# A change to a kernel

A Trainium2 kernel in raw Bass. Each change is traced through the code before it is run; then its result is given, and at the end why.

## The inputs

From the reference program:

~~~python
kernel_name = 'mk_xattn_ffn_d1_seqx_r8_8b2222'
~~~

The reference program's inputs, by name, type and shape:

~~~text
x: float32 [8, 128, 128]
ctx_1024: float32 [8, 120, 128]
L0_xattn_Wq: float32 [128, 128]
L0_xattn_bq: float32 [128]
L0_xattn_Wk: float32 [128, 128]
L0_xattn_bk: float32 [128]
L0_xattn_Wv: float32 [128, 128]
L0_xattn_bv: float32 [128]
L0_ffn_gate_w: float32 [8, 128]
L0_ffn_w1: float32 [8, 512, 128]
L0_ffn_w2: float32 [8, 128, 512]
L0_ffn_w3: float32 [8, 512, 128]
~~~

## The kernel

This version passes the check below. Parts that the changes do not touch are left out, as marked.

~~~python
from contextlib import ExitStack
import concourse.bass as bass
from concourse import mybir
F32 = mybir.dt.float32
BF16 = mybir.dt.bfloat16
F32R = mybir.dt.float32r
I32 = mybir.dt.int32
U32 = mybir.dt.uint32
ALU = mybir.AluOpType
# ... lines 10 to 19 stand in the diff
    E = small.shape[1] - 3 * D - 2
    H = w1T.shape[1] // E
    HC = H // P
    assert S == P and D == P and E == 8 and 4 * P <= 512 and H == 512
    G, TG = 2, B // 2
    TOK = B * S
    K2 = 2
    EPS = 1e-5
# ... lines 28 to 36 stand in the diff
        def sem(name):
            return ctx.enter_context(nc.semaphore(name))
        bank = [ctx.enter_context(nc.psum_tensor(f"bank{i}", [P, 512], F32)) for i in range(8)]
        x_sb = sb("x_sb", [P, B, D])
        ctxT_sb = sb("ctxT_sb", [P, B, C])
# ... lines 42 to 47 left out
        w1_sb = sb("w1_sb", [P, E * H])
        w3_sb = sb("w3_sb", [P, E * H])
        w2_sb = sb("w2_sb", [P, E * H])
        w_hi = [sb(f"w{k}_hi", [P, E * H], F32R) for k in (1, 3)]
        w_lo = [sb(f"w{k}_lo", [P, E * H], F32R) for k in (1, 3)]
        ident = sb("ident", [P, P])
        before = sb("before", [P, P], BF16)
        ones = sb("ones", [P, P], BF16)
# ... lines 56 to 74 stand in the diff
        kT = sb("kT", [P, B, C])
# ... lines 76 to 88 stand in the diff
        vexp = sb("vexp", [P, B])
        vden = sb("vden", [P, B])
        oh = sb("oh", [P, K2, B, E])
# ... lines 92 to 97 stand in the diff
        ov_end = sb("ov_end", [P, E])
        ov_total = sb("ov_total", [P, 1], I32)
        ov_passed = sb("ov_passed", [P, NOV, E])
        ov_before = sb("ov_before", [P, NOV, E])
        ov_expert = sb("ov_expert", [P, NOV])
# ... lines 103 to 106 left out
        ov_cnt = sb("ov_cnt", [P, NOV])
        ov_left = sb("ov_left", [P, NOV])
# ... lines 109 to 131 stand in the diff
        ps_s = [ps_s, ps_rank]
# ... lines 133 to 139 stand in the diff
        s_w1, s_w3, s_w2 = sem("s_w1"), sem("s_w3"), sem("s_w2")
        s_raw = sem("s_raw")
        s_const = sem("s_const")
        s_ones, s_zero, s_warm = sem("s_ones"), sem("s_zero"), sem("s_warm")
        s_empty, s_filled = sem("s_empty"), sem("s_filled")
        s_stat, s_mv, s_eps, s_rstd, s_xb = (sem(n) for n in ("s_stat", "s_mv", "s_eps", "s_rstd", "s_xb"))
        s_xn, s_x2n, s_twin = sem("s_xn"), sem("s_x2n"), sem("s_twin")
        s_turn, s_xnT = sem("s_turn"), sem("s_xnT")
        s_q, s_qT, s_k, s_kT, s_v, s_vsb = (sem(n) for n in ("s_q", "s_qT", "s_k", "s_kT", "s_v", "s_vsb"))
        s_score, s_smax, s_nmax, s_probs, s_rsum = (
# ... lines 150 to 175 stand in the diff
        chunks = [(k, slice(e * H, (e + 1) * H)) for e in range(E) for k in range(2)]
        w13 = (w1_sb, w3_sb)
        block = ctx.enter_context(nc.Block())
        @block.sync
        def _(sp):
# ... lines 181 to 184 left out
            sp.dma_start(small_sb[:, :], small).then_inc(s_small, 16)
            sp.dma_start(ctxT_sb[:, :, :], cv).then_inc(s_ctx, 16)
            sp.dma_start(bv_sb[:, :], bv.rearrange("(o d) -> o d", o=1).broadcast_to([P, D])).then_inc(s_bv, 16)
            half = E * H // 2
            def weights(w_sb, w, s_w):
                for c in range(2):
# ... lines 191 to 222 stand in the diff
            nc.gpsimd.memset(before[:, :], 1.0).then_inc(s_raw, 1)
            nc.gpsimd.memset(minus_half[:, :], -0.5).then_inc(s_const, 1)
            pool.wait_ge(s_raw, 2)
            nc.gpsimd.affine_select(out=ident[:, :], in_=ident[:, :], compare_op=ALU.not_equal, fill=1.0,
# ... lines 227 to 235 stand in the diff
                pool.wait_ge(s_eps, k + 1)
                nc.gpsimd.tensor_tensor(grp(rstd[:, n], g), grp(vareps[:, n], g), minus_half[:, 0:TG],
                                        ALU.pow).then_inc(s_rstd, 1)
            rsqrt(0, 0)
# ... lines 240 to 292 stand in the diff
                act.wait_ge(s_k, g + 1)
                nc.scalar.activation(grp(kT, g), ps_k[:, 0:TG * C], ACT.Identity,
                                     bias=bk_sb[:, 0:1]).then_inc(s_kT, 1)
            def copy_v(g):
                act.wait_ge(s_v, g + 1)
                nc.scalar.activation(grp(v_sb, g), ps_v[0:C, :], ACT.Copy).then_inc(s_vsb, 1)
# ... lines 299 to 305 left out
            def softmax(g):
                act.wait_ge(s_nmax, g + 1)
                for t in range(g * TG, (g + 1) * TG):
                    k = t % TG
                    ins = nc.scalar.activation(probs[:, t, :], ps_s[g][:, k * C:(k + 1) * C], ACT.Exp,
# ... lines 311 to 316 left out
            def copy_x2nT(g):
                for h in range(2):
                    act.wait_ge(s_turn2, 2 * g + h + 1)
                    t, w = g * TG + h * TG // 2, TG // 2
                    nc.scalar.activation(x2nT[:, t:t + w], ps_x2n[h][:, 0:w * P],
                                         ACT.Copy).then_inc(s_x2nT, 1)
            def twin_rows(g):
# ... lines 324 to 329 stand in the diff
            def high_parts(lo, hi):
                for c in range(lo, hi):
                    k, cols = chunks[c]
                    act.wait_ge((s_w1, s_w3)[k], 32)
                    nc.scalar.activation(w_hi[k][:, cols], w13[k][:, cols], ACT.Copy).then_inc(s_whi, 1)
# ... lines 335 to 344 left out
            copy_pT(0)
            softmax(1)
# ... lines 347 to 370 stand in the diff
            def silu(j):
# ... lines 372 to 401 stand in the diff
                    if n:
                        dve.wait_ge(s_x1, t + 1)
                    ins = dve_.bn_stats(stats[:, n, t, :], src[:, t, :])
                ins.then_inc(s_stat, 1)
                dve.wait_ge(s_stat, k + 1)
                for t in range(g * TG, (g + 1) * TG):
                    ins = dve_.bn_aggr(meanvar[:, n, t, :], stats[:, n, t, :])
# ... lines 409 to 437 left out
            def link(ins):
                route[0] += 1
                ins.then_inc(s_route, 1)
                dve.wait_ge(s_route, route[0])
            def of(t, g):
                return t[:, :, g * TG:(g + 1) * TG]
            def top_two(g):
# ... lines 445 to 447 left out
                for t in range(g * TG, (g + 1) * TG):
                    ins = dve_.max(top[:, t, :], gate(t))
                link(ins)
                for t in range(g * TG, (g + 1) * TG):
                    ins = dve_.max_index(topi[:, t, :], top[:, t, :], gate(t))
# ... lines 453 to 457 left out
                dve_.tensor_tensor(grp(member, g), grp(oh[:, 0], g), grp(oh[:, 1], g), ALU.add).then_inc(s_mem, 1)
                dve_.tensor_tensor(grp(vdiff, g), grp(top, g)[:, :, 1], grp(top, g)[:, :, 0],
                                   ALU.subtract).then_inc(s_vd, 1)
            def pair_weights(g):
# ... lines 462 to 478 stand in the diff
                    dve.wait_ge(s_whi, c + 1)
                    dve_.tensor_tensor(w_lo[k][:, cols], w13[k][:, cols], w_hi[k][:, cols],
                                       ALU.subtract).then_inc(s_wlo, 1)
            dve.wait_ge(s_x[0], 16)
# ... lines 483 to 494 left out
            dve_.tensor_copy(grp(v_sb, 1), ps_v[0:C, :].rearrange("p (t d) -> p t d", t=TG)).then_inc(s_vsb, 1)
            residual(0)
            norm_stats(1, 0, x1)
            row_sum(1)
# ... lines 499 to 521 stand in the diff
                link(dve_.tensor_reduce(ov_expert[:, :], ov_passed[:, :, :], AX.X, ALU.add))
                link(dve_.tensor_tensor(ov_before[:, :, :], ov_passed[:, :, :],
                                        ov_n[:, :].unsqueeze(1).broadcast_to([P, NOV, E]), ALU.mult))
                link(dve_.tensor_reduce(ov_first[:, :], ov_before[:, :, :], AX.X, ALU.add))
                link(dve_.tensor_tensor(ov_k[:, :], iota_ov[:, :], ov_first[:, :], ALU.subtract))
                link(dve_.tensor_tensor(ov_is[:, :, :], iota_e[:, :].unsqueeze(1).broadcast_to([P, NOV, E]),
                                        ov_expert[:, :].unsqueeze(2).broadcast_to([P, NOV, E]), ALU.is_equal))
                link(dve_.tensor_tensor(ov_isn[:, :, :], ov_is[:, :, :],
                                        count[:, :].unsqueeze(1).broadcast_to([P, NOV, E]), ALU.mult))
                link(dve_.tensor_reduce(ov_cnt[:, :], ov_isn[:, :, :], AX.X, ALU.add))
                link(dve_.scalar_tensor_tensor(out=ov_left[:, :], in0=ov_k[:, :], scalar=float(-P), in1=ov_cnt[:, :],
                                               op0=ALU.mult, op1=ALU.add))
# ... lines 534 to 539 stand in the diff
                link(dve_.tensor_scalar(ov_expert[:, :], ov_expert[:, :], float(E - 1), None, ALU.min))
                link(dve_.tensor_scalar(ov_rowf[:, :], ov_expert[:, :], float(REG), float(CAP), ALU.mult, ALU.add))
                link(dve_.tensor_scalar(ov_colf[:, :], ov_expert[:, :], float(H), None, ALU.mult))
                link(dve_.tensor_scalar(ov_k[:, :], ov_k[:, :], float(OVT - 1), float(P), ALU.min, ALU.mult))
                link(dve_.tensor_tensor(ov_col[:, :, :], each(ov_colf),
                                        iota_hc[:, :].unsqueeze(1).broadcast_to([P, NOV, HC]), ALU.add))
                link(dve_.tensor_tensor(ov_rowf[:, :], ov_k[:, :], ov_rowf[:, :], ALU.add))
                link(dve_.scalar_tensor_tensor(out=ov_row[:, :, :], in0=each(ov_left), scalar=0.0, in1=each(ov_rowf),
# ... lines 548 to 566 stand in the diff
                                   ALU.subtract).then_inc(s_xgT, 1)
            def hidden(j):
                dve.wait_ge(s_sil, j + 1)
# ... lines 570 to 604 stand in the diff
                    pe.wait_ge(s_vsb, g)
                for t in range(g * TG, (g + 1) * TG):
                    k = t % TG
                    last = mm(ps_v[0:C, k * D:(k + 1) * D], ctxT_sb[:, t, :], wv_sb, start=True, stop=True)
                last.then_inc(s_v, 1)
            def turn_xn(g):
                for t in range(g * TG, (g + 1) * TG):
                    k = t % TG
                    pe.wait_ge(s_xn, t + 1)
                    last = nc.tensor.transpose(ps_xn[g][:, k * P:(k + 1) * P], xn[:, t, :], ident[:, :])
# ... lines 615 to 659 left out
            def count_before(g):
# ... lines 661 to 667 left out
                for t in range(tiles):
                    later = max(t + 1 - lo, 0)
                    last = mm(r[:, later:, :], ones[:, :],
# ... lines 671 to 673 left out
            def keep_busy(bank, n):
                for _ in range(n):
                    mm(bank[:, :], ones[:, :], ones[:, :].unsqueeze(1).broadcast_to([P, 4, P]),
                       start=True, stop=True)
            pe.wait_ge(s_ones, 1)
# ... lines 679 to 686 stand in the diff
            queries(0)
# ... lines 688 to 700 left out
            gates(0)
# ... lines 702 to 734 stand in the diff
                mm(ps[:, 0:CAP], w_lo[k][:, at], xT[:, 0, :], start=False, stop=False)
                return mm(ps[:, 0:CAP], w_hi[k][:, at], xT[:, 0, :], start=False, stop=True)
            def up(j):
                e, c = j // HC, j % HC
                at = slice(e * H + c * P, e * H + (c + 1) * P)
# ... lines 740 to 745 left out
                if j > 1:
                    pe.wait_ge(s_hid, j - 1)
                split_product(ps_b[j % 2], xgT[e % 2], 1, at).then_inc(s_b, 1)
            def down(j):
                e, c = j // HC, j % HC
                if c == 0 and e > 1:
# ... lines 752 to 783 stand in the diff
    from concourse.bass_utils import run_bass_kernel_spmd
    E, H, D = inputs["L0_ffn_w1"].shape
    P = 128
# ... lines 787 to 799 left out
    for name, a in arrays.items():
        a = np.ascontiguousarray(a)
# ... lines 802 to 808 stand in the diff
~~~

## The check

Each version is built for the chip and then run in the instruction-level simulator with its race detector on. The run must end, and the outputs must be finite and agree with the reference within bounds. A version can fail by a data race, a semaphore race, a deadlock, NaN or inf, wrong values, a read of memory that it has not written, or a refusal by the build. The simulator fills memory that was never written with NaN and refuses most reads of bytes that still belong to an earlier tile.

## Change 1, to the kernel above

~~~diff
--- before.py
+++ after.py
@@ -10,10 +10,10 @@
 ACT = mybir.ActivationFunctionType
 AX = mybir.AxisListType
 P = 128
-CAP = 320
-LANES = [min(P, CAP - at) for at in range(0, CAP, P)]
-KT = len(LANES)
-OV_AT = 1
+KT, L = 3, 96
+CAP = KT * L
+KP = 3
+NY = 4
 def build(nc, x, ctxT, small, bv, w1T, w3T, w2T, out):
     B, S, D = x.shape
     C = ctxT.shape[1] // B
@@ -28,9 +28,10 @@
     SCALE = float(D) ** -0.5
     OVT = -(-(TOK - CAP) // P)
     NOV = K2 * OVT
-    REG = CAP + OVT * P
-    DR = D + 2
-    expert_rows = nc.dram_tensor("expert_rows", [E * REG, DR], F32, kind="Internal").ap()
+    REG, AHEAD = CAP + OVT * P, P
+    DR = D + 1
+    expert_rows = nc.dram_tensor("expert_rows", [AHEAD + E * REG, DR], F32, kind="Internal").ap()
+    parts = nc.dram_tensor("parts", [K2 * TOK + E * CAP + P, D], F32, kind="Internal").ap()
     with ExitStack() as ctx:
         def sb(name, shape, dt=F32):
             return ctx.enter_context(nc.sbuf_tensor(name, shape, dt))
@@ -56,19 +57,18 @@
         region = sb("region", [P, E], BF16)
         iota_e = sb("iota_e", [P, E], I32)
         iota_ov = sb("iota_ov", [P, NOV], I32)
+        iota_step = sb("iota_step", [P, OVT], I32)
         iota_hc = sb("iota_hc", [P, HC], I32)
-        iota_step = sb("iota_step", [P, OVT], I32)
+        col_row = sb("col_row", [P, KT, L], I32)
         lane = sb("lane", [P, 1], I32)
         spare_id = sb("spare_id", [P, 1], I32)
         minus_half = sb("minus_half", [P, B])
         zeros8 = sb("zeros8", [P, E])
         warm = sb("warm", [P, 1])
-        empty_rows = sb("empty_rows", [P, KT, DR])
         stats = sb("stats", [P, 2, B, 6])
         meanvar = sb("meanvar", [P, 2, B, 2])
         vareps = sb("vareps", [P, 2, B])
         rstd = sb("rstd", [P, 2, B])
-        xb = sb("xb", [P, B, D])
         xn = sb("xn", [P, B, D])
         xnT = sb("xnT", [P, B, P])
         qT = sb("qT", [P, B, P])
@@ -76,13 +76,16 @@
         v_sb = sb("v_sb", [C, B, D])
         smax = sb("smax", [P, B])
         nmax = sb("nmax", [P, B])
-        probs = sb("probs", [P, B, C])
+        xb = x_sb
+        probs, pT, x2nT = xn[:, :, 0:C], xnT[0:C, :, :], qT
         psums = sb("psums", [P, B])
         rsum = sb("rsum", [P, B])
-        pT = sb("pT", [C, B, P])
         x1 = sb("x1", [P, B, D])
         tok = sb("tok", [P, K2, B, DR])
-        x2nT = sb("x2nT", [P, B, P])
+        wts = sb("wts", [P, K2, B])
+        x_hi = sb("x_hi", [P, B, D], F32R)
+        x_lo = sb("x_lo", [P, B, D], F32R)
+        onehot = sb("onehot", [P, B, CAP], F32R)
         top = sb("top", [P, B, 8])
         topi = sb("topi", [P, B, 8], U32)
         vdiff = sb("vdiff", [P, B])
@@ -92,6 +95,7 @@
         member = sb("member", [P, B + 1, E], BF16)
         pick = sb("pick", [P, K2, B, E])
         slot = sb("slot", [P, K2, B], U32)
+        pick_row = sb("pick_row", [P, B, E])
         count = sb("count", [P, E])
         ov_over = sb("ov_over", [P, E, OVT])
         ov_n = sb("ov_n", [P, E])
@@ -109,23 +113,29 @@
         ov_colf = sb("ov_colf", [P, NOV])
         ov_valid = sb("ov_valid", [P, NOV, HC])
         ov_spare = sb("ov_spare", [P, NOV, HC])
+        ov_mask = sb("ov_mask", [P, NOV, HC], I32)
+        ov_keep = sb("ov_keep", [P, NOV, HC])
         ov_rowf = sb("ov_rowf", [P, NOV])
         ov_row = sb("ov_row", [P, NOV, HC], I32)
         ov_col = sb("ov_col", [P, NOV, HC], I32)
-        xg = sb("xg", [P, E, KT, DR])
+        xg = sb("xg", [L, E, KT, DR])
         xgT = [sb(f"xgT{p}", [P, 2, CAP], F32R) for p in range(2)]
-        sil = [sb(f"sil{p}", [P, CAP]) for p in range(2)]
-        hT = [sb(f"hT{p}", [P, CAP]) for p in range(HC)]
-        yT = [sb(f"yT{p}", [P, CAP]) for p in range(2)]
-        y_sb = [xb[:, p * KT:(p + 1) * KT, :] for p in range(2)]
         def flat(t):
             return t[:, :, :].rearrange("p b d -> p (b d)")
-        ov_w = [xn[:, k, :] for k in range(3)]
-        ov_x = flat(xnT)[:, 0:DR]
-        ov_xT, ov_sil, ov_hT, ov_y = (qT[:, k, :] for k in range(4))
-        ov_num = sb("ov_num", [P, 1])
-        ov_rows, ov_cols, ov_valids, ov_spares = (flat(t) for t in (ov_row, ov_col, ov_valid, ov_spare))
+        hT = [flat(kT)[:, c * CAP:(c + 1) * CAP] for c in range(3)] + [flat(ctxT_sb)[:, 0:CAP]]
+        yT = [flat(ctxT_sb)[:, (p + 1) * CAP:(p + 2) * CAP] for p in range(2)]
+        sil = [flat(xn)[:, p * CAP:(p + 1) * CAP] for p in range(2)]
+        y_sb = [flat(qT)[:, p * KT * D:(p + 1) * KT * D] for p in range(2)]
+        y_sb += [flat(x_sb)[:, p * KT * D:(p + 1) * KT * D] for p in range(2)]
+        part = [w1_sb[:, c * B * D:(c + 1) * B * D].rearrange("p (b d) -> p b d", b=B) for c in range(K2)]
+        def ov_room(k, n=P):
+            return w3_sb[:, k * 2 * P:k * 2 * P + n]
+        ov_w = [ov_room(k) for k in range(3)]
+        ov_x, ov_xc = ov_room(3, DR), ov_room(4, DR)
+        ov_xT, ov_sil, ov_hT = (ov_room(k) for k in range(5, 8))
+        ov_y = sb("ov_y", [P, D])
         ov_id = sb("ov_id", [P, 1], U32)
+        ov_rows, ov_cols, ov_masks, ov_spares, ov_keeps = (flat(t) for t in (ov_row, ov_col, ov_mask, ov_spare, ov_keep))
         ps_turn, ps_q, ps_k, ps_v, ps_s, ps_pT, ps_av, ps_rank = bank
         ps_xn, ps_q = [ps_turn, ps_av], [ps_q, ps_pT]
         ps_gate = [ps_q[0], ps_k]
@@ -133,7 +143,7 @@
         ps_rank = [ps_pT, ps_rank]
         ps_x2n = [ps_turn, ps_v]
         ps_xT, ps_a, ps_b, ps_y, ps_yr = bank[0], [bank[1], bank[2]], [bank[4], bank[5]], [bank[3], bank[6]], bank[7]
-        ps_ovxT, ps_ova, ps_ovb, ps_ovy = (b[:, 0:P] for b in (ps_yr, ps_a[0], ps_b[0], ps_y[(OV_AT + 1) % 2]))
+        ps_ovxT, ps_ova, ps_ovb, ps_ovy = (b[:, 0:P] for b in (ps_xT, ps_a[0], ps_b[0], ps_y[0]))
         s_x = [sem(f"s_x_in{g}") for g in range(G)]
         s_small, s_bv = sem("s_small"), sem("s_bv")
         s_ctx = sem("s_ctx")
@@ -150,26 +160,34 @@
             sem(n) for n in ("s_score", "s_smax", "s_nmax", "s_probs", "s_rsum"))
         s_pTp, s_pT, s_av, s_x1 = (sem(n) for n in ("s_pTp", "s_pT", "s_av", "s_x1"))
         s_turn2, s_x2nT, s_gate = sem("s_turn2"), sem("s_x2nT"), sem("s_gate")
-        s_stored, s_spare = sem("s_stored"), sem("s_spare")
         s_vd, s_ve, s_pw = sem("s_vd"), sem("s_ve"), sem("s_pw")
         s_mem, s_rank, s_route, s_slot = sem("s_mem"), sem("s_rank"), sem("s_route"), sem("s_slot")
         s_ovtot, s_ovtab = sem("s_ovtot"), sem("s_ovtab")
         s_whi, s_wlo, s_xhi = (sem(n) for n in ("s_whi", "s_wlo", "s_xhi"))
+        s_x2hi, s_x2lo, s_pick, s_onehot, s_picked = (
+            sem(n) for n in ("s_x2hi", "s_x2lo", "s_pick", "s_onehot", "s_picked"))
         s_put = [sem(f"s_put{t}") for t in range(B)]
         s_xg = [sem(f"s_xg{e}") for e in range(E)]
-        s_xT, s_xgT, s_a, s_b, s_sil, s_hid, s_d, s_yT, s_yr, s_ysb, s_add = (
-            sem(n) for n in ("s_xT", "s_xgT", "s_a", "s_b", "s_sil", "s_hid", "s_d", "s_yT", "s_yr",
-                             "s_ysb", "s_add"))
-        s_ovload, s_ovt, s_ovxT, s_ova, s_ovsil, s_ovb, s_ovh, s_ovd, s_ovy, s_ovnum, s_ovid, s_ovgo, s_ovadd = (
-            sem(n) for n in ("s_ovload", "s_ovt", "s_ovxT", "s_ova", "s_ovsil", "s_ovb", "s_ovh", "s_ovd",
-                             "s_ovy", "s_ovnum", "s_ovid", "s_ovgo", "s_ovadd"))
+        s_xT, s_xgT, s_a, s_b, s_sil, s_hid, s_d, s_yT, s_yr, s_ysb = (
+            sem(n) for n in ("s_xT", "s_xgT", "s_a", "s_b", "s_sil", "s_hid", "s_d", "s_yT", "s_yr", "s_ysb"))
+        s_out = [sem(f"s_out{p}") for p in range(NY)]
+        s_landed = sem("s_landed")
+        s_part = [sem(f"s_part{g}") for g in range(G)]
+        s_half, s_sum = sem("s_half"), sem("s_sum")
+        s_stored = sem("s_stored")
+        s_ovload, s_ovclean, s_ovt, s_ovxT, s_ova, s_ovsil, s_ovb, s_ovh, s_ovd, s_ovy, s_ovid, s_ovgo, s_ovput = (
+            sem(n) for n in ("s_ovload", "s_ovclean", "s_ovt", "s_ovxT", "s_ova", "s_ovsil", "s_ovb", "s_ovh",
+                             "s_ovd", "s_ovy", "s_ovid", "s_ovgo", "s_ovput"))
+        s_ovzero = sem("s_ovzero")
         def grp(t, g):
             return t[:, g * TG:(g + 1) * TG]
-        KF = CAP // P
-        def pieces(e):
-            whole, rest = e * REG, e * REG + KF * P
-            return ((expert_rows[whole:rest, :].rearrange("(k p) r -> p k r", p=P), P, slice(0, KF)),
-                    (expert_rows[rest:whole + CAP, :], CAP - KF * P, KF))
+        def region_rows(e):
+            at = AHEAD + e * REG
+            return expert_rows[at:at + CAP, :].rearrange("(p k) r -> p k r", k=KT)
+        def part_rows(c, g):
+            at = (c * B + g * TG) * S
+            return parts[at:at + TG * S, :].rearrange("(b s) d -> s b d", s=S)
+        out_rows = out.rearrange("(b s) d -> s b d", s=S)
         def overflow_steps(eng):
             eng.wait_ge(s_ovtot, 1)
             return eng.value_load(ov_total[0:1, 0:1], min_val=0, max_val=NOV * HC)
@@ -191,32 +209,30 @@
                     sp.dma_start(w_sb[:, c * half:(c + 1) * half], w[:, c * half:(c + 1) * half]).then_inc(s_w, 16)
             weights(w1_sb, w1T, s_w1)
             weights(w3_sb, w3T, s_w3)
-            sp.wait_ge(s_empty, 2)
-            for e in range(E):
-                for rows, lanes, k in pieces(e):
-                    sp.dma_start(rows, empty_rows[0:lanes, k, :]).then_inc(s_filled, 16)
+            sp.wait_ge(s_empty, 3)
+            regions = expert_rows[AHEAD:, :].rearrange("(e r) d -> e r d", e=E)
+            sp.dma_start(regions[:, 0:CAP, :].rearrange("e (p k) d -> p e (k d)", k=KT),
+                         xg[:, :, :, :].rearrange("p e k d -> p e (k d)")).then_inc(s_filled, 16)
             weights(w2_sb, w2T, s_w2)
-            sp.wait_ge(s_x[0], 16)
-            sp.dma_start(out[TOK:TOK + KT * P, :].rearrange("(k p) d -> p k d", p=P),
-                         x_sb[:, 0:KT, :]).then_inc(s_spare, 16)
-            base_rows = out[0:TOK, :].rearrange("(b s) d -> s b d", s=S)
-            for g in range(G):
-                sp.wait_ge(s_x1, (g + 1) * TG)
-                sp.dma_start(grp(base_rows, g), grp(x1, g)).then_inc(s_stored, 16)
             for t in range(B):
                 sp.wait_ge(s_put[t], 16 * K2)
-            for e in range(E):
-                for rows, lanes, k in pieces(e):
-                    sp.dma_start(xg[0:lanes, e, k, :], rows).then_inc(s_xg[e], 16)
+            for e in (*range(KP, E), *range(KP)):
+                sp.dma_start(xg[:, e, :, :], region_rows(e)).then_inc(s_xg[e], 16)
             n = overflow_steps(sp)
             sp.wait_ge(s_ovtab, 1)
             with sp.Fori(0, n) as i:
                 sp.wait_ge(s_ovid, i + 1)
                 row = sp.value_load(ov_rows[0:1, bass.ds(i, 1)], min_val=0, max_val=E * REG - P)
                 col = sp.value_load(ov_cols[0:1, bass.ds(i, 1)], min_val=0, max_val=E * H - P)
-                sp.dma_start(ov_x[:, :], expert_rows[bass.ds(row, P), :]).then_inc(s_ovload, 16)
+                sp.dma_start(ov_x, expert_rows[AHEAD:, :][bass.ds(row, P), :]).then_inc(s_ovload, 16)
                 for k, w in enumerate((w1T, w3T, w2T)):
                     sp.dma_start(ov_w[k], w[:, bass.ds(col, P)]).then_inc(s_ovload, 16)
+            sp.wait_ge(s_landed, 1)
+            for c in range(K2):
+                sp.dma_start(grp(part[c], 0), part_rows(c, 0)).then_inc(s_part[0], 16)
+            sp.wait_ge(s_sum, 1)
+            sp.dma_start(grp(out_rows, 0), grp(x1, 0)).then_inc(s_stored, 16)
+            sp.wait_ge(s_stored, 32)
         @block.gpsimd
         def _(pool):
             nc.gpsimd.memset(ident[:, :], 0.0).then_inc(s_raw, 1)
@@ -227,9 +243,10 @@
                                     base=0, pattern=[[-1, P]], channel_multiplier=1).then_inc(s_const, 1)
             nc.gpsimd.affine_select(out=before[:, :], in_=before[:, :], compare_op=ALU.is_gt, fill=0.0,
                                     base=0, pattern=[[1, P]], channel_multiplier=-1).then_inc(s_const, 1)
-            pool.wait_ge(s_empty, 1)
-            nc.gpsimd.iota(empty_rows[:, :, D].bitcast(I32), pattern=[[P, KT]], base=TOK,
-                           channel_multiplier=1).then_inc(s_empty, 1)
+            nc.gpsimd.memset(xg[:, E // 2:, :, :], 0.0).then_inc(s_empty, 1)
+            pool.wait_ge(s_empty, 2)
+            nc.gpsimd.iota(xg[:, :, :, D].bitcast(I32), pattern=[[CAP, E], [1, KT]], base=K2 * TOK,
+                           channel_multiplier=KT).then_inc(s_empty, 1)
             def rsqrt(n, g):
                 k = n * G + g
                 pool.wait_ge(s_const, 1)
@@ -240,53 +257,49 @@
             rsqrt(0, 1)
             for t, pattern, b, m in ((iota_e[:, :], [[1, E]], 0, 0), (iota_ov[:, :], [[1, NOV]], 0, 0),
                                      (iota_step[:, :], [[P, OVT]], CAP, 0), (lane[:, :], [[0, 1]], 0, 1),
-                                     (spare_id[:, :], [[0, 1]], TOK, 1), (iota_hc[:, :], [[P, HC]], 0, 0),
+                                     (spare_id[:, :], [[0, 1]], K2 * TOK + E * CAP, 1), (iota_hc[:, :], [[P, HC]], 0, 0),
+                                     (col_row[:, :, :], [[1, KT], [KT, L]], 0, 0),
                                      (tok[:, 0, :, D].bitcast(I32), [[P, B]], 0, 1),
-                                     (tok[:, 1, :, D].bitcast(I32), [[P, B]], 0, 1)):
+                                     (tok[:, 1, :, D].bitcast(I32), [[P, B]], TOK, 1)):
                 nc.gpsimd.iota(t, pattern=pattern, base=b, channel_multiplier=m).then_inc(s_const, 1)
-            pool.wait_ge(s_const, 11)
-            nc.gpsimd.tensor_scalar(region[:, :], iota_e[:, :], REG / P, None, ALU.mult).then_inc(s_const, 1)
+            pool.wait_ge(s_const, 12)
+            nc.gpsimd.tensor_scalar(region[:, :], iota_e[:, :], REG / P, AHEAD / P, ALU.mult,
+                                    ALU.add).then_inc(s_const, 1)
             pool.wait_ge(s_bv, 16)
             for g in range(G):
-                pool.wait_ge(s_x[g], 16)
+                pool.wait_ge(s_xn, (g + 1) * TG)
                 nc.gpsimd.tensor_tensor(grp(xb, g), grp(x_sb, g), bv_sb[:, :].unsqueeze(1).broadcast_to([P, TG, D]),
                                         ALU.add).then_inc(s_xb, 1)
             rsqrt(1, 0)
             rsqrt(1, 1)
-            pool.wait_ge(s_filled, 32 * E)
+            pool.wait_ge(s_filled, 16)
             for g in range(G):
                 pool.wait_ge(s_slot, g + 1)
-                pool.wait_ge(s_pw, 3 * (g + 1))
                 pool.wait_ge(s_twin, g + 1)
                 for t in range(g * TG, (g + 1) * TG):
                     for c in range(K2):
                         nc.gpsimd.indirect_dma_start(
                             expert_rows[:, :], bass.IndirectOffsetOnAxis(ap=slot[:, c, t:t + 1], axis=0),
                             tok[:, c, t, :], None).then_inc(s_put[t], 16)
-            def overflow():
-                with pool.Fori(0, n) as i:
-                    pool.wait_ge(s_ovy, i + 1)
-                    pool.sem_inc(s_ovgo, 1)
+            for e in range(E):
+                pool.wait_ge(s_xg[e], 16)
+                pool.wait_ge(s_ysb, e + 1)
+                for k in range(KT):
                     nc.gpsimd.indirect_dma_start(
-                        out[:, :], bass.IndirectOffsetOnAxis(ap=ov_id[:, 0:1], axis=0), ov_y, None,
-                        compute_op=ALU.add).then_inc(s_ovadd, 16)
-                    pool.wait_ge(s_ovadd, 16 * i + 16)
-                    pool.sem_inc(s_ovid, 1)
+                        parts[:, :], bass.IndirectOffsetOnAxis(ap=xg[:, e, k, D:D + 1].bitcast(U32), axis=0),
+                        y_sb[e % NY][0:L, k * D:(k + 1) * D], None).then_inc(s_out[e % NY], 16)
             n = overflow_steps(pool)
-            pool.wait_ge(s_spare, 16)
-            pool.wait_ge(s_stored, 32)
-            for e in range(E):
-                if e:
-                    pool.wait_ge(s_add, 16 * KT * e)
-                if e == OV_AT:
-                    overflow()
-                for k in range(KT):
-                    pool.wait_ge(s_ysb, KT * e + k + 1)
-                    m = LANES[k]
-                    nc.gpsimd.indirect_dma_start(
-                        out[:, :], bass.IndirectOffsetOnAxis(ap=xg[0:m, e, k, D:D + 1].bitcast(U32), axis=0),
-                        y_sb[e % 2][0:m, k, :], None, compute_op=ALU.add).then_inc(s_add, 16)
-            pool.wait_ge(s_add, 16 * KT * E)
+            with pool.Fori(0, n) as i:
+                pool.wait_ge(s_ovy, i + 1)
+                pool.sem_inc(s_ovgo, 1)
+                nc.gpsimd.indirect_dma_start(
+                    parts[:, :], bass.IndirectOffsetOnAxis(ap=ov_id[:, 0:1], axis=0), ov_y[:, :],
+                    None).then_inc(s_ovput, 16)
+                pool.wait_ge(s_ovput, 16 * i + 16)
+                pool.sem_inc(s_ovid, 1)
+            for p in range(NY):
+                pool.wait_ge(s_out[p], 16 * KT * E // NY)
+            pool.sem_inc(s_landed, 1)
         @block.scalar
         def _(act):
             def copy_kT(g):
@@ -324,6 +337,9 @@
                 act.wait_ge(s_x2n, (g + 1) * TG)
                 nc.scalar.activation(grp(tok[:, 1], g)[:, :, 0:D], grp(tok[:, 0], g)[:, :, 0:D],
                                      ACT.Copy).then_inc(s_twin, 1)
+            def high_rows(g):
+                act.wait_ge(s_x2n, (g + 1) * TG)
+                nc.scalar.activation(grp(x_hi, g), grp(tok[:, 0], g)[:, :, 0:D], ACT.Copy).then_inc(s_x2hi, 1)
             def exp_of_difference(g):
                 act.wait_ge(s_vd, g + 1)
                 nc.scalar.activation(grp(vexp, g), grp(vdiff, g), ACT.Exp).then_inc(s_ve, 1)
@@ -347,24 +363,22 @@
             copy_pT(1)
             high_parts(0, 6)
             copy_x2nT(0)
+            high_rows(0)
             twin_rows(0)
             copy_x2nT(1)
             twin_rows(1)
+            high_rows(1)
+            high_parts(6, 10)
             exp_of_difference(0)
-            high_parts(6, 12)
             exp_of_difference(1)
-            high_parts(12, 16)
+            high_parts(10, 16)
             act.wait_ge(s_warm, 1)
             nc.scalar.activation(warm[:, :], zeros8[:, 0:1], ACT.Silu).then_inc(s_warm, 1)
-            n = overflow_steps(act)
-            def overflow():
-                with act.Fori(0, n) as i:
-                    act.wait_ge(s_ovt, i + 1)
-                    nc.scalar.activation(ov_xT, ps_ovxT, ACT.Copy).then_inc(s_ovxT, 1)
-                    act.wait_ge(s_ova, i + 1)
-                    nc.scalar.activation(ov_sil, ps_ova, ACT.Silu).then_inc(s_ovsil, 1)
             def copy_xgT(e):
-                act.wait_ge(s_xT, e + 1)
+                if e < KP:
+                    act.wait_ge(s_picked, B * (e + 1))
+                else:
+                    act.wait_ge(s_xT, e - KP + 1)
                 if e > 1:
                     act.wait_ge(s_b, HC * (e - 1))
                 nc.scalar.activation(xgT[e % 2][:, 0, :], ps_xT[:, 0:CAP], ACT.Copy).then_inc(s_xhi, 1)
@@ -372,30 +386,49 @@
                 act.wait_ge(s_a, j + 1)
                 if j > 1:
                     act.wait_ge(s_hid, j - 1)
-                nc.scalar.activation(sil[j % 2][:, :], ps_a[j % 2][:, 0:CAP], ACT.Silu).then_inc(s_sil, 1)
+                nc.scalar.activation(sil[j % 2], ps_a[j % 2][:, 0:CAP], ACT.Silu).then_inc(s_sil, 1)
             def copy_yT(e):
                 act.wait_ge(s_d, HC * (e + 1))
                 if e > 1:
                     act.wait_ge(s_yr, e - 1)
-                nc.scalar.activation(yT[e % 2][:, :], ps_y[e % 2][:, 0:CAP], ACT.Copy).then_inc(s_yT, 1)
+                nc.scalar.activation(yT[e % 2], ps_y[e % 2][:, 0:CAP], ACT.Copy).then_inc(s_yT, 1)
+            def copy_rows(e):
+                act.wait_ge(s_yr, e + 1)
+                if e >= NY:
+                    act.wait_ge(s_out[e % NY], 16 * KT * (e // NY))
+                nc.scalar.activation(y_sb[e % NY][0:L, :], ps_yr[0:L, 0:KT * D], ACT.Copy).then_inc(s_ysb, 1)
             copy_xgT(0)
             for e in range(E):
-                if e == OV_AT + 1:
-                    overflow()
                 for c in range(HC):
                     silu(HC * e + c)
                     if c == 1 and e:
                         copy_yT(e - 1)
-                    if c == 2 and e + 1 < E:
+                    if c == 2 and e + 1 < E and e + 1 >= KP:
                         copy_xgT(e + 1)
+                    if c == 3 and e + 1 < KP:
+                        copy_xgT(e + 1)
+                if e:
+                    copy_rows(e - 1)
             copy_yT(E - 1)
+            n = overflow_steps(act)
+            copy_rows(E - 1)
+            with act.Fori(0, n) as i:
+                act.wait_ge(s_ovt, i + 1)
+                nc.scalar.activation(ov_xT, ps_ovxT, ACT.Copy).then_inc(s_ovxT, 1)
+                act.wait_ge(s_ova, i + 1)
+                nc.scalar.activation(ov_sil, ps_ova, ACT.Silu).then_inc(s_ovsil, 1)
+            act.wait_ge(s_landed, 1)
+            for c in range(K2):
+                act.dma_start(grp(part[c], 1), part_rows(c, 1)).then_inc(s_part[1], 16)
+            act.wait_ge(s_sum, 2)
+            act.dma_start(grp(out_rows, 1), grp(x1, 1)).then_inc(s_stored, 16)
         @block.vector
         def _(dve):
             dve_ = nc.vector
             dve_.memset(ones[:, :], 1.0).then_inc(s_ones, 1)
             dve_.memset(member[:, B, :], 0.0).then_inc(s_zero, 1)
             dve_.memset(zeros8[:, :], 0.0).then_inc(s_zero, 1)
-            dve_.memset(empty_rows[:, :, :], 0.0).then_inc(s_empty, 1)
+            dve_.memset(xg[:, 0:E // 2, :, :], 0.0).then_inc(s_empty, 1)
             def norm_stats(n, g, src):
                 k = n * G + g
                 for t in range(g * TG, (g + 1) * TG):
@@ -462,17 +495,27 @@
                 dve.wait_ge(s_ve, g + 1)
                 dve_.tensor_scalar(grp(vden, g), grp(vexp, g), 1.0, None, ALU.add).then_inc(s_pw, 1)
                 dve.wait_ge(s_pw, 3 * g + 1)
-                dve_.reciprocal(grp(tok[:, 0], g)[:, :, D + 1], grp(vden, g)).then_inc(s_pw, 1)
+                dve_.reciprocal(grp(wts[:, 0], g), grp(vden, g)).then_inc(s_pw, 1)
                 dve.wait_ge(s_pw, 3 * g + 2)
-                dve_.tensor_tensor(grp(tok[:, 1], g)[:, :, D + 1], grp(vexp, g), grp(tok[:, 0], g)[:, :, D + 1],
-                                   ALU.mult).then_inc(s_pw, 1)
+                dve_.tensor_tensor(grp(wts[:, 1], g), grp(vexp, g), grp(wts[:, 0], g), ALU.mult).then_inc(s_pw, 1)
             def slots(g):
                 dve.wait_ge(s_rank, g + 1)
                 r = ps_rank[g][:, 0:TG * E].unsqueeze(1).broadcast_to([P, K2, TG * E])
                 link(dve_.tensor_tensor(of(pick, g).rearrange("p c t e -> p c (t e)"), r,
                                         of(oh, g).rearrange("p c t e -> p c (t e)"), ALU.mult))
-                with nc.allow_low_precision("whole numbers below 8192"):
+                with nc.allow_low_precision("whole numbers below 8704"):
                     dve_.tensor_reduce(of(slot, g), of(pick, g), AX.X, ALU.add).then_inc(s_slot, 1)
+                dve_.tensor_tensor(grp(pick_row, g), grp(pick[:, 0], g), grp(pick[:, 1], g), ALU.add).then_inc(s_pick, 1)
+            def low_rows(g):
+                dve.wait_ge(s_x2hi, g + 1)
+                dve_.tensor_tensor(grp(x_lo, g), grp(tok[:, 0], g)[:, :, 0:D], grp(x_hi, g),
+                                   ALU.subtract).then_inc(s_x2lo, 1)
+            def one_hots(e, lo, hi):
+                for t in range(lo, hi):
+                    if e:
+                        dve.wait_ge(s_picked, B * (e - 1) + t + 1)
+                    dve_.tensor_scalar(onehot[:, t, :], flat(col_row), float(AHEAD + e * REG), pick_row[:, t, e:e + 1],
+                                       ALU.add, ALU.is_equal).then_inc(s_onehot, 1)
             def low_parts(lo, hi):
                 for c in range(lo, hi):
                     k, cols = chunks[c]
@@ -499,23 +542,26 @@
             residual(1)
             normalise(1, 0, x1, tok[:, 0], s_x2n)
             norm_stats(1, 1, x1)
+            low_rows(0)
             normalise(1, 1, x1, tok[:, 0], s_x2n)
-            dve.wait_ge(s_const, 11)
+            dve.wait_ge(s_const, 13)
             top_two(0)
-            pair_weights(0)
             slots(0)
             top_two(1)
-            pair_weights(1)
             slots(1)
-            link(dve_.tensor_copy(count[:, :], ps_rank[1][:, TG * E:(TG + 1) * E]))
-            link(dve_.tensor_tensor(ov_over[:, :, :], count[:, :].unsqueeze(2).broadcast_to([P, E, OVT]),
-                                    iota_step[:, :].unsqueeze(1).broadcast_to([P, E, OVT]), ALU.is_gt))
-            link(dve_.tensor_reduce(ov_n[:, :], ov_over[:, :, :], AX.X, ALU.add))
-            link(dve_.tensor_tensor_scan(ov_end[:, :], ov_n[:, :], zeros8[:, :], 0.0, ALU.add, ALU.add))
-            dve_.tensor_scalar(ov_total[:, :], ov_end[:, E - 1:E], float(HC), None, ALU.mult).then_inc(s_ovtot, 1)
-            low_parts(0, 4)
+            dve.wait_ge(s_pick, 2)
+            one_hots(0, 0, B)
+            low_rows(1)
+            low_parts(0, 2)
             def each(t):
                 return t[:, :].unsqueeze(2).broadcast_to([P, NOV, HC])
+            def overflow_count():
+                link(dve_.tensor_copy(count[:, :], ps_rank[1][:, TG * E:(TG + 1) * E]))
+                link(dve_.tensor_tensor(ov_over[:, :, :], count[:, :].unsqueeze(2).broadcast_to([P, E, OVT]),
+                                        iota_step[:, :].unsqueeze(1).broadcast_to([P, E, OVT]), ALU.is_gt))
+                link(dve_.tensor_reduce(ov_n[:, :], ov_over[:, :, :], AX.X, ALU.add))
+                link(dve_.tensor_tensor_scan(ov_end[:, :], ov_n[:, :], zeros8[:, :], 0.0, ALU.add, ALU.add))
+                dve_.tensor_scalar(ov_total[:, :], ov_end[:, E - 1:E], float(HC), None, ALU.mult).then_inc(s_ovtot, 1)
             def overflow_table():
                 link(dve_.tensor_tensor(ov_passed[:, :, :], ov_end[:, :].unsqueeze(1).broadcast_to([P, NOV, E]),
                                         iota_ov[:, :].unsqueeze(2).broadcast_to([P, NOV, E]), ALU.is_le))
@@ -534,6 +580,9 @@
                 link(dve_.tensor_scalar(ov_left[:, :], ov_left[:, :], float(-CAP), None, ALU.add))
                 every_lane = lane[:, :].unsqueeze(2).broadcast_to([P, NOV, HC])
                 link(dve_.tensor_tensor(ov_valid[:, :, :], each(ov_left), every_lane, ALU.is_gt))
+                link(dve_.tensor_scalar(ov_mask[:, :, :], ov_valid[:, :, :], -1.0, None, ALU.mult))
+                link(dve_.tensor_scalar(ov_keep[:, :, :], iota_hc[:, :].unsqueeze(1).broadcast_to([P, NOV, HC]), 0.0,
+                                        None, ALU.is_gt))
                 link(dve_.tensor_tensor(ov_spare[:, :, :], each(ov_left), every_lane, ALU.is_le))
                 link(dve_.tensor_tensor(ov_spare[:, :, :], ov_spare[:, :, :],
                                         spare_id[:, :].unsqueeze(2).broadcast_to([P, NOV, HC]), ALU.mult))
@@ -548,19 +597,6 @@
                                                op0=ALU.is_gt, op1=ALU.mult))
                 dve.sem_inc(s_ovid, 1)
                 dve.sem_inc(s_ovtab, 1)
-            n = overflow_steps(dve)
-            def overflow():
-                with dve.Fori(0, n) as i:
-                    dve.wait_ge(s_ovload, 64 * i + 64)
-                    dve_.tensor_tensor(ov_num[:, :], ov_x[:, D:D + 1].bitcast(I32), ov_valids[:, bass.ds(i, 1)],
-                                       ALU.mult).then_inc(s_ovnum, 1)
-                    dve.wait_ge(s_ovnum, i + 1)
-                    dve_.tensor_tensor(ov_id[:, :], ov_num[:, :], ov_spares[:, bass.ds(i, 1)], ALU.add)
-                    dve.wait_ge(s_ovb, i + 1)
-                    dve.wait_ge(s_ovsil, i + 1)
-                    dve_.tensor_tensor(ov_hT, ps_ovb, ov_sil, ALU.mult).then_inc(s_ovh, 1)
-                    dve.wait_ge(s_ovd, i + 1)
-                    dve_.tensor_scalar(ov_y, ps_ovy, ov_x[:, D + 1:D + 2], None, ALU.mult).then_inc(s_ovy, 1)
             def low_xgT(e):
                 dve.wait_ge(s_xhi, e + 1)
                 dve_.tensor_tensor(xgT[e % 2][:, 1, :], ps_xT[:, 0:CAP], xgT[e % 2][:, 0, :],
@@ -570,35 +606,65 @@
                 dve.wait_ge(s_b, j + 1)
                 if j >= HC:
                     dve.wait_ge(s_d, j - HC + 1)
-                dve_.tensor_tensor(hT[j % HC][:, :], ps_b[j % 2][:, 0:CAP], sil[j % 2][:, :],
+                dve_.tensor_tensor(hT[j % HC], ps_b[j % 2][:, 0:CAP], sil[j % 2],
                                    ALU.mult).then_inc(s_hid, 1)
-            def weigh(e):
-                dve.wait_ge(s_yr, e + 1)
-                if e > 1:
-                    dve.wait_ge(s_add, 16 * KT * (e - 1))
-                for k, m in enumerate(LANES):
-                    dve_.tensor_scalar(y_sb[e % 2][0:m, k, :], ps_yr[0:m, k * D:(k + 1) * D],
-                                       xg[0:m, e, k, D + 1:D + 2], None, ALU.mult).then_inc(s_ysb, 1)
-            overflow_table()
             low_xgT(0)
             for e in range(E):
-                if e == OV_AT + 1:
-                    overflow()
                 for c in range(HC):
                     hidden(HC * e + c)
-                    if c == 2 and e + 1 < E:
-                        low_xgT(e + 1)
-                if e:
-                    weigh(e - 1)
-                if e + 2 < E:
-                    low_parts(2 * (e + 2), 2 * (e + 3))
-            weigh(E - 1)
+                    if e + 1 < KP:
+                        one_hots(e + 1, *((0, 3), (3, 6), (6, B), (B, B))[c])
+                        if c == 0:
+                            low_parts(2 * e + 2, 2 * e + 3)
+                        if c == 2:
+                            low_parts(2 * e + 3, 2 * e + 4)
+                        if c == 3:
+                            low_xgT(e + 1)
+                    elif e + 1 < E:
+                        if c < 2:
+                            low_parts(2 * e + 2 + c, 2 * e + 3 + c)
+                        if c == 2:
+                            low_xgT(e + 1)
+                if e == 0:
+                    overflow_count()
+                if e == E - 4:
+                    overflow_table()
+                if e == E - 3:
+                    pair_weights(0)
+                    pair_weights(1)
+                    dve_.memset(ov_y[:, :], 0.0).then_inc(s_ovzero, 1)
+            n = overflow_steps(dve)
+            dve.wait_ge(s_ovzero, 1)
+            with dve.Fori(0, n) as i:
+                dve.wait_ge(s_ovload, 64 * i + 64)
+                dve_.tensor_tensor(ov_xc.bitcast(I32), ov_x.bitcast(I32), ov_masks[:, bass.ds(i, 1)].broadcast_to([P, DR]),
+                                   ALU.bitwise_and).then_inc(s_ovclean, 1)
+                dve.wait_ge(s_ovclean, i + 1)
+                dve_.tensor_tensor(ov_id[:, :], ov_xc[:, D:D + 1].bitcast(I32), ov_spares[:, bass.ds(i, 1)], ALU.add)
+                dve.wait_ge(s_ovb, i + 1)
+                dve.wait_ge(s_ovsil, i + 1)
+                dve_.tensor_tensor(ov_hT, ps_ovb, ov_sil, ALU.mult).then_inc(s_ovh, 1)
+                dve.wait_ge(s_ovd, i + 1)
+                dve_.scalar_tensor_tensor(out=ov_y[:, :], in0=ov_y[:, :], scalar=ov_keeps[:, bass.ds(i, 1)], in1=ps_ovy,
+                                          op0=ALU.mult, op1=ALU.add).then_inc(s_ovy, 1)
+            for g in range(G):
+                dve.wait_ge(s_part[g], 16 * K2)
+                for c in range(K2):
+                    for t in range(g * TG, (g + 1) * TG):
+                        ins = dve_.scalar_tensor_tensor(out=x1[:, t, :], in0=part[c][:, t, :], scalar=wts[:, c, t:t + 1],
+                                                        in1=x1[:, t, :], op0=ALU.mult, op1=ALU.add)
+                    ins.then_inc((s_half, s_sum)[c], 1)
+                    if c == 0:
+                        dve.wait_ge(s_half, g + 1)
         @block.tensor
         def _(pe):
             mm = nc.tensor.matmul
             def keys(g):
                 if g:
                     pe.wait_ge(s_kT, g)
+                else:
+                    pe.wait_ge(s_small, 16)
+                    pe.wait_ge(s_ctx, 16)
                 mm(ps_k[:, 0:TG * C], wk_sb, grp(ctxT_sb, g), start=True, stop=True).then_inc(s_k, 1)
             def values(g):
                 if g:
@@ -679,8 +745,6 @@
             for i in range(8):
                 keep_busy(bank[i], 2)
             pe.wait_ge(s_const, 3)
-            pe.wait_ge(s_small, 16)
-            pe.wait_ge(s_ctx, 16)
             turn_xn(0)
             keys(0)
             turn_xn(1)
@@ -702,33 +766,30 @@
             turn_x2n(1)
             gates(1)
             pe.wait_ge(s_zero, 1)
-            pe.wait_ge(s_const, 12)
+            pe.wait_ge(s_const, 13)
             pe.wait_ge(s_pT, 2)
             count_before(0)
             keep_busy(ps_av, 4)
             count_before(1)
-            for t in range(B):
-                pe.wait_ge(s_put[t], 16 * K2)
-                keep_busy(ps_av, 5)
-            n = overflow_steps(pe)
-            def overflow():
-                pe.wait_ge(s_ysb, KT * OV_AT)
-                pe.wait_ge(s_yT, OV_AT)
-                pe.wait_ge(s_hid, HC * (OV_AT + 1))
-                with pe.Fori(0, n) as i:
-                    pe.wait_ge(s_ovload, 64 * i + 64)
-                    nc.tensor.transpose(ps_ovxT, ov_x[:, 0:D], ident[:, :]).then_inc(s_ovt, 1)
-                    pe.wait_ge(s_ovxT, i + 1)
-                    mm(ps_ova, ov_w[0], ov_xT, start=True, stop=True).then_inc(s_ova, 1)
-                    mm(ps_ovb, ov_w[1], ov_xT, start=True, stop=True).then_inc(s_ovb, 1)
-                    pe.wait_ge(s_ovh, i + 1)
-                    mm(ps_ovy, ov_w[2], ov_hT, start=True, stop=True).then_inc(s_ovd, 1)
-            def turn_rows(e):
-                pe.wait_ge(s_xg[e], 32)
+            keep_busy(ps_av, 6)
+            def pick_tokens(e):
                 if e:
                     pe.wait_ge(s_xgT, e)
-                for k, m in enumerate(LANES):
-                    last = nc.tensor.transpose(ps_xT[:, k * P:k * P + m], xg[0:m, e, k, 0:D], ident[0:m, 0:m])
+                for t in range(B):
+                    pe.wait_ge(s_onehot, B * e + t + 1)
+                    if t % TG == 0:
+                        pe.wait_ge(s_x2hi, t // TG + 1)
+                    mm(ps_xT[:, 0:CAP], x_hi[:, t, :], onehot[:, t, :], start=(t == 0), stop=False)
+                for t in range(B):
+                    if t % TG == 0:
+                        pe.wait_ge(s_x2lo, t // TG + 1)
+                    mm(ps_xT[:, 0:CAP], x_lo[:, t, :], onehot[:, t, :], start=False,
+                       stop=(t == B - 1)).then_inc(s_picked, 1)
+            def turn_rows(e):
+                pe.wait_ge(s_xg[e], 16)
+                pe.wait_ge(s_xgT, e)
+                for k in range(KT):
+                    last = nc.tensor.transpose(ps_xT[:, k * L:(k + 1) * L], xg[:, e, k, 0:D], ident[0:L, 0:L])
                 last.then_inc(s_xT, 1)
             def split_product(ps, xT, k, at):
                 mm(ps[:, 0:CAP], w_hi[k][:, at], xT[:, 1, :], start=True, stop=False)
@@ -752,32 +813,44 @@
                     pe.wait_ge(s_yT, e - 1)
                 pe.wait_ge(s_hid, j + 1)
                 at = slice(e * H + c * D, e * H + (c + 1) * D)
-                mm(ps_y[e % 2][:, 0:CAP], w2_sb[:, at], hT[c][:, :], start=(c == 0),
+                mm(ps_y[e % 2][:, 0:CAP], w2_sb[:, at], hT[c], start=(c == 0),
                    stop=(c == HC - 1)).then_inc(s_d, 1)
             def turn_out(e):
                 pe.wait_ge(s_yT, e + 1)
                 if e:
-                    pe.wait_ge(s_ysb, KT * e)
-                for k, m in enumerate(LANES):
-                    last = nc.tensor.transpose(ps_yr[0:m, k * P:k * P + D], yT[e % 2][:, k * P:k * P + m],
+                    pe.wait_ge(s_ysb, e)
+                for k in range(KT):
+                    last = nc.tensor.transpose(ps_yr[0:L, k * D:(k + 1) * D], yT[e % 2][:, k * L:(k + 1) * L],
                                                ident[:, :])
                 last.then_inc(s_yr, 1)
+            pick_tokens(0)
             pe.wait_ge(s_w2, 32)
-            turn_rows(0)
             for j in range(E * HC):
                 e, c = j // HC, j % HC
-                if j == HC * (OV_AT + 1):
-                    overflow()
                 up(j)
-                if j > 1:
+                if j > 1 and not (c == 0 and 0 < e < KP):
                     down(j - 2)
-                if c == 2 and e + 1 < E:
+                if c == 2 and e + 1 < E and e + 1 >= KP:
                     turn_rows(e + 1)
+                if c == 3 and e + 1 < KP:
+                    pick_tokens(e + 1)
+                    down(j - 1)
                 if c == 3 and e:
                     turn_out(e - 1)
             down(E * HC - 2)
             down(E * HC - 1)
+            n = overflow_steps(pe)
             turn_out(E - 1)
+            pe.wait_ge(s_xgT, E)
+            pe.wait_ge(s_yT, E - 1)
+            with pe.Fori(0, n) as i:
+                pe.wait_ge(s_ovclean, i + 1)
+                nc.tensor.transpose(ps_ovxT, ov_xc[:, 0:D], ident[:, :]).then_inc(s_ovt, 1)
+                pe.wait_ge(s_ovxT, i + 1)
+                mm(ps_ova, ov_w[0], ov_xT, start=True, stop=True).then_inc(s_ova, 1)
+                mm(ps_ovb, ov_w[1], ov_xT, start=True, stop=True).then_inc(s_ovb, 1)
+                pe.wait_ge(s_ovh, i + 1)
+                mm(ps_ovy, ov_hT, ov_w[2], start=True, stop=True).then_inc(s_ovd, 1)
 def kernel(**inputs):
     import numpy as np
     import concourse.bacc as bacc
@@ -802,7 +875,7 @@
         feeds[f"in_{name}"] = a
         args.append(nc.dram_tensor(f"in_{name}", a.shape, mybir.dt.from_np(a.dtype), kind="ExternalInput").ap())
     tokens = inputs["x"].shape[0] * inputs["x"].shape[1]
-    res = nc.dram_tensor("out_rows", (tokens + KT * P, D), F32, kind="ExternalOutput").ap()
+    res = nc.dram_tensor("out_rows", (tokens, D), F32, kind="ExternalOutput").ap()
     build(nc, *args, res)
     r = run_bass_kernel_spmd(nc, [feeds], core_ids=[0])
-    return r.results[0]["out_rows"][:tokens].reshape(inputs["x"].shape)
+    return r.results[0]["out_rows"].reshape(inputs["x"].shape)
~~~

### Trace

1. Diff in order.
- Constants: CAP 320→288 (KT=3, L=96), KP=3, NY=4.
- DRAM: `expert_rows` gains AHEAD=128 rows and DR drops to 129. `parts` is new, with K2*TOK+E*CAP+P rows.
- SBUF: `xb`, `probs`, `pT`, `x2nT`, `hT`, `yT`, `sil`, `y_sb`, `part` and the `ov_*` rooms become aliases. `x_hi`, `x_lo`, `onehot`, `wts`, `pick_row` and `col_row` are new.
- PSUM: overflow moves to banks 0, 1, 4, 3.
- Semaphores: s_x2hi, s_x2lo, s_pick, s_onehot, s_picked, s_out, s_landed, s_part, s_half, s_sum, s_ovclean, s_ovput, s_ovzero.
- SP: one fill DMA, loads of experts 3..7 then 0..2, overflow, then final loads and store.
- Pool: `xg` fill and ids, in-place `xb`, scatters to `parts`.
- ACT: `high_rows`, `copy_rows`, group 1's final DMAs.
- DVE: `one_hots`, `low_rows`, later overflow and weights, final sum.
- PE: `pick_tokens` for experts 0..2, `turn_rows` for 3..7, overflow last.
- Host: the result has only token rows.

2. Sizes. The one-hot split `(0, 3), (3, 6), (6, B)` and four 128-column tiles per bank fit B=8, so TOK=1024, OVT=6, NOV=12, REG=1056. `region` is 8.25e+1, at most 58.75 = 235/4, exact in bf16's eight bits. Slots stay below 128+8448=8576, under 8704. Three 288-column pieces (864) must fit in B*C; `ctx_1024` is [8, 120, 128], so C=120 makes 960. `y_sb` needs 768 of 1024, `part` 2048 of 4096. New `onehot` (9216 B) and `x_hi`/`x_lo` (8192 B) replace several larger buffers, so space shrinks.

3. Do one-hot columns agree with loaded rows? `col_row` at (k,l) is k+3l; `region_rows` puts row 3p+k at `xg[p,e,k]`, and `turn_rows` writes it at column 96k+p. They agree. A token not in expert e has `pick_row` 0, while the smallest compared number is 128, so it matches nothing.

4. Constant counts. `s_const` receives 3 setup increments, nine iotas (12), then `region` (13). Pool waits 12, DVE and PE 13. `s_empty`: one DVE memset and one Pool memset make 2, the id iota makes 3, and SP waits 3 before the fill. Pool waits `s_filled, 16` before any scatter, and SP reloads `xg` only after every `s_put`. Closed.

5. Is an alias overwritten before its old reader ends?
- `xb` into `x_sb`: Pool waits `s_xn, (g + 1) * TG`, which follows normalisation's read of that group.
- `probs` over `xn`: scores need queries, which need `turn_xn`, per group.
- `pT` over `xnT` and `x2nT` over `qT`: each follows its group's product through the attention chain.
- `hT`, `yT`, `sil`, `y_sb`: all wait on expert products, after `pick_tokens(0)`, which waits for one-hots issued after `slots(1)`, hence after gates and residuals.

6. Could `pick_tokens(0)` write bank 0 while ACT reads `ps_x2n[0]`? `s_onehot` follows `top_two(1)`, which follows gates(1) and both copies of `x2nT`. Ordered. Bank 5, `ps_rank[0]`, is read by `slots(0)` before the same point.

7. Bank 7 is sharper: `overflow_count` now reads `ps_rank[1]` after `hidden(3)`, while `turn_out` writes that bank. First `turn_out(0)` is at j=7, after `down(5)` with `pe.wait_ge(s_hid, j + 1)` = 6. `hidden(5)` stands behind the linked copy in DVE order, so the read is finished.

8. Cycle between the pickers? At j=3 PE issues `up(3)`, `down(1)`, then waits for one-hots 9..16. DVE issues them after `hidden(0)`, `hidden(1)`, `hidden(2)`, which need at most `s_b` 3, already issued. Their waits are `s_picked` 1..8, met by expert 0's low pass. ACT does `silu(3)`, then `copy_xgT(1)` at `s_picked` 16; `low_xgT(1)` comes after `hidden(3)`. `down(2)` follows the pick and j=4 skips it; j=5 issues `down(3)`. For e=1, j=7 does picks, `down(6)` and `turn_out(0)`, and j=8 skips. At j=10 `turn_rows(3)` starts; j=12 issues `down(10)`. Every down occurs once, no cycle.

9. Earlier on DVE, `low_rows(0)` waits `s_x2hi` 1. ACT needs `copy_x2nT(0)`, fed by group 0's rows, already normalised. The printed part shows no dependence on the later `normalise(1, 1)`. Low parts: 0-1 before the loop, 2-3 at e=0, 4-5 at e=1, 6-7 at e=2, 14-15 at e=6; complete.

10. Output scatter. `copy_rows(4)` waits `s_out[0]` 48 = three DMAs of 16, before reusing `y_sb[0]`. Per slot the final total is 96 = 16*3*8/4. This waits for full counts, as the Trainium skill's DMA page demands of increments that share a semaphore. Empty ids 2048+288e+3p+k are unique; spares begin at 4352 and end at 4479, inside 4480 rows. Token ids cover 0..2047 once, so `part` reads only written rows.

11. Overflow. `ov_w`, `ov_x` and temporaries occupy `w3_sb` columns 0..2047, experts 0..3. `s_ovid` is raised only by `overflow_table` at e=4, after their low parts. Rows past an expert's count may hold NaN: `ov_masks` is -1 or 0 and the bitwise AND clears raw bits, which the Trainium skill says pass unconverted in bit-vector mode. `ov_y` is zeroed, then `ov_keeps` is 0 at chunk 0 and 1 later. `ov_hT` as lhsT yields token rows directly. `s_ovput` is awaited before `s_ovid` rises, so neither `ov_id` nor `ov_y` changes under the scatter. PE waits `s_xgT` 8 and `s_yT` 7 before banks 0 and 3; `s_hid` 32 covers 1 and 4.

12. Are `wts` ready with no direct wait on the last `s_pw`? The skill says the DRAIN after every DVE op does not make a same-engine read-after-write safe. Here the later `memset(ov_y...)` increments `s_ovzero`, and DVE waits for it; its queue is strict FIFO, so the weights precede. Between c=0 and c=1, `s_half` separates the updates of `x1`. Final loads follow `s_landed`, stores follow `s_sum` 1 and 2, and SP waits 32 stored.

13. The riskiest new access is the delayed bank 7 read, closed by `down(5)`'s `s_hid` wait. Remaining doubt concerns the unprinted count matmul lines. No fault was reached; a pass is expected.

Verdict before the run: it passes the check (chance of passing: 82 in 100).

### Result

The version passed the check. It also gave the right result on a Trainium2 chip.

## Why change 1 passed

A near version failed with a data race:

~~~text
RaceCondition: Single-core race (core 0)
WRITE(parts) without proper synchronization with prior op WRITE(parts) that updates s_out0 to 16, but this WRITE only waited on s_out0 >= 0. Both are SDMA packets (numbered per (queue, engine) ring, over the whole run, in the order their producers registered them): prior is packet #16 on SWDGE queue 0 (qPoolDynamic) engine 15; current is packet #19 on SWDGE queue 0 (qPoolDynamic) engine 15: same ring (engine 15), but no packet from #16 up to (not including) #19 carries DMB or WB, and a bit on the later packet itself orders nothing before it. Remedy: DMB or WB on the earlier packet (or one betw [cut]
[cut]
~~~

From that version to this one (the hunks that bear on the fault; 5 others are left out):

~~~diff
--- before.py
+++ after.py
@@ -32,5 +32,5 @@
     DR = D + 1
     expert_rows = nc.dram_tensor("expert_rows", [AHEAD + E * REG, DR], F32, kind="Internal").ap()
-    parts = nc.dram_tensor("parts", [K2 * TOK + CAP, D], F32, kind="Internal").ap()
+    parts = nc.dram_tensor("parts", [K2 * TOK + E * CAP + P, D], F32, kind="Internal").ap()
     with ExitStack() as ctx:
         def sb(name, shape, dt=F32):
@@ -211,7 +210,8 @@
             weights(w1_sb, w1T, s_w1)
             weights(w3_sb, w3T, s_w3)
-            sp.wait_ge(s_empty, 2)
-            for e in range(E):
-                sp.dma_start(region_rows(e), empty_rows[:, :, :]).then_inc(s_filled, 16)
+            sp.wait_ge(s_empty, 3)
+            regions = expert_rows[AHEAD:, :].rearrange("(e r) d -> e r d", e=E)
+            sp.dma_start(regions[:, 0:CAP, :].rearrange("e (p k) d -> p e (k d)", k=KT),
+                         xg[:, :, :, :].rearrange("p e k d -> p e (k d)")).then_inc(s_filled, 16)
             weights(w2_sb, w2T, s_w2)
             for t in range(B):
@@ -244,6 +244,7 @@
             nc.gpsimd.affine_select(out=before[:, :], in_=before[:, :], compare_op=ALU.is_gt, fill=0.0,
                                     base=0, pattern=[[1, P]], channel_multiplier=-1).then_inc(s_const, 1)
-            pool.wait_ge(s_empty, 1)
-            nc.gpsimd.iota(empty_rows[:, :, D].bitcast(I32), pattern=[[1, KT]], base=K2 * TOK,
+            nc.gpsimd.memset(xg[:, E // 2:, :, :], 0.0).then_inc(s_empty, 1)
+            pool.wait_ge(s_empty, 2)
+            nc.gpsimd.iota(xg[:, :, :, D].bitcast(I32), pattern=[[CAP, E], [1, KT]], base=K2 * TOK,
                            channel_multiplier=KT).then_inc(s_empty, 1)
             def rsqrt(n, g):
@@ -257,5 +258,5 @@
             for t, pattern, b, m in ((iota_e[:, :], [[1, E]], 0, 0), (iota_ov[:, :], [[1, NOV]], 0, 0),
                                      (iota_step[:, :], [[P, OVT]], CAP, 0), (lane[:, :], [[0, 1]], 0, 1),
-                                     (spare_id[:, :], [[0, 1]], K2 * TOK, 1), (iota_hc[:, :], [[P, HC]], 0, 0),
+                                     (spare_id[:, :], [[0, 1]], K2 * TOK + E * CAP, 1), (iota_hc[:, :], [[P, HC]], 0, 0),
                                      (col_row[:, :, :], [[1, KT], [KT, L]], 0, 0),
                                      (tok[:, 0, :, D].bitcast(I32), [[P, B]], 0, 1),
~~~

The easiest place to break is the result scatter into `parts`. Every expert scatters all 288 rows, unused slots included, and Pool puts no wait on `s_out` between experts.

In the near version one `empty_rows` tile filled every region, its ids starting at `base=K2 * TOK`, and `parts` had `K2 * TOK + CAP` rows. Unused slots of different experts could therefore carry the same id. Its message reports two WRITEs to `parts`, the earlier raising `s_out0` to 16, with no barrier between packets #16 and #19 on one ring. Likely these are expert 0's and expert 1's k=0 scatters: 16 token scatters come first, then three per expert.

Here `pattern=[[CAP, E], [1, KT]], base=K2 * TOK` and `channel_multiplier=KT` give the id 2048+288e+3p+k, so each expert has its own 288 spare rows, 2048 to 4351. `spare_id` starts at 4352, and `parts` has 4480 rows. The token ids, 0 to 1023 and 1024 to 2047, each occur once. Overflow writes that repeat a row are separated by `pool.wait_ge(s_ovput, 16 * i + 16)`.

The rule is the skill's DMA page: two DMAs on one engine that write the same rows are not ordered by it; a wait for the first one's full completion count orders them. Disjoint rows need no order.

The trace in hindsight. The forecast was right. Step 10 decided it: unique empty ids, spares 4352 to 4479 inside 4480 rows. Step 13 ranks the bank 7 read as riskiest, though the near run broke at the scatter.

Step 1 is false in part of "become aliases": the parent's `y_sb` was already a view of `xb`, and its `ov_w` and `ov_x` were views of `xn` and `xnT`; they only move to other buffers. Step 2 is false in "replace several larger buffers": `onehot` takes 9216 bytes, while no removed buffer exceeds 4096; the total still shrinks. Step 11 is false in "`s_ovid` is raised only by `overflow_table`": `pool.sem_inc(s_ovid, 1)` raises it each trip too; only the first raise is the table's.

Steps 5 and 6 rested partly on left-out waits in attention and `top_two`; step 12 took FIFO as completion order. The pass settles the doubt about the count matmul for this check's inputs.

To carry over. When accumulating scatters become plain scatters with dummy rows for unused slots, compute the dummy ids of every DMA that can be in flight together and check that they are disjoint or separated by a full completion wait.
